# A change to a kernel

A Trainium2 kernel in raw Bass. Each change is traced through the code before it is run; then its result is given, and at the end why.

## The inputs

From the reference program:

~~~python
kernel_name = 'mk_metaformer_d2_conv_nchw512_r4_e0ccdc'
~~~

The reference program's inputs, by name, type and shape:

~~~text
x: float32 [16, 128, 24, 24]
L0_conv_codebook: float32 [1024]
L0_conv_bias: float32 [128]
L0_ffn_Wg: float32 [128, 8]
L0_ffn_W1: float32 [8, 128, 512]
L0_ffn_W2: float32 [8, 512, 128]
L1_conv_bias: float32 [128]
L1_conv_up_filter: float32 [12]
L1_conv_down_filter: float32 [12]
L1_ffn_router_w: float32 [128, 8]
L1_ffn_w1: float32 [8, 128, 256]
L1_ffn_w2: float32 [8, 256, 128]
L1_ffn_w3: float32 [8, 128, 256]
~~~

## The kernel

This version passes the check below. Parts that the changes do not touch are left out, as marked.

~~~python
from contextlib import ExitStack, contextmanager
import numpy as np
import concourse.bass as bass
from concourse import mybir
F32 = mybir.dt.float32
F32R = mybir.dt.float32r
I32 = mybir.dt.int32
U32 = mybir.dt.uint32
ALU = mybir.AluOpType
ACT = mybir.ActivationFunctionType
AX = mybir.AxisListType
P = 128
IMAGES, SIDE = 16, 24
# ... lines 14 to 16 left out
EXPERTS = 8
FF = 512
BLOCKS = 2 * TILES + EXPERTS
TABLE = BLOCKS + 8
REGION = TOKENS + P
SPARE = TABLE - 2 * TILES
PAY = 132
DEST, WEIGHT = P, P + 1
NORM_STEPS, PICK_STEPS, PLACE_STEPS = 3, 6, 4
# ... lines 26 to 33 left out
QT = 5
IG = 4
IMAGE_GROUPS = IMAGES // IG
GROUPS = IMAGE_GROUPS * QT
NC = IG * P
# ... lines 39 to 41 left out
UP = 58
PAIRS = UP // 2
PPX = 2 * UP
# ... lines 45 to 61 left out
def need(eng, sem, value, beat=None):
    if isinstance(value, int) and value <= 0:
        return
    eng.wait_ge(sem, value)
    if beat is not None:
        eng.sem_inc(beat, 1)
def last_user(n, ring, turn):
    return n - ring if n >= ring else max(m for m in range(turn) if m % ring == n) - turn
def groups(eng, step):
    for q in range(QT):
        step(0, q)
    with eng.Fori(1, IMAGE_GROUPS) as ig:
        for q in range(QT):
            step(ig, q)
def before(ig, q):
    if q:
        return ig, q - 1
    return None if isinstance(ig, int) and ig == 0 else (ig - 1, QT - 1)
# ... lines 80 to 82 left out
    def after(self, ins, beat=None):
        ins.then_inc(self.sem, 1)
        self.n += 1
        need(self.eng, self.sem, self.base + self.n, beat)
def conv0_phase(nc, io, x1d):
    with ExitStack() as ctx:
        sb = lambda n, s, d=F32: ctx.enter_context(nc.sbuf_tensor(n, s, d))
# ... lines 90 to 102 left out
        ps = [ctx.enter_context(nc.psum_tensor(f"c0_acc{i}", [P, 512], F32)) for i in range(4)]
        consts_in, x_in = sem("c0_consts_in"), [sem(f"c0_x_in{i}") for i in range(4)]
# ... lines 105 to 118 left out
        def _(sp):
            for q in range(4):
                sp.dma_start(x[:, q * Q:(q + 1) * Q, :], io["xh"][:, q * Q:(q + 1) * Q, :]).then_inc(x_in[q], 16)
            with sp.Fori(0, CIN // WRING) as it:
# ... lines 123 to 134 left out
        def _(act):
            for dst, name in ((bias[:], "bias0"), (mean_w[:], "mean_w"), (check[:], "check"), (osign[:], "osign")):
                act.dma_start(dst, io[name]).then_inc(consts_in, 16)
# ... lines 138 to 150 left out
        def _(pe):
            pe.wait_ge(consts_in, 64)
# ... lines 153 to 159 left out
            with pe.Fori(0, CIN // WRING) as it:
# ... lines 161 to 169 left out
        def _(dve):
            dve.sem_inc(acc_free, WRING)
            ch = Chain(dve, chain)
            dve.wait_ge(consts_in, 64)
            for q in range(4):
                cols = slice(q * Q, (q + 1) * Q)
                dve.wait_ge(x_in[q], 16)
                nc.vector.tensor_reduce(part[:, 0, cols], x[:, cols, :], AX.X, ALU.add).then_inc(sums, 1)
            for q in range(4):
                cols = slice(q * Q, (q + 1) * Q)
                dve.wait_ge(mean_ready, q + 1)
                for k in range(4):
                    c = slice(q * Q + k * SIDE, q * Q + (k + 1) * SIDE)
                    ins = nc.vector.tensor_tensor(
                        pad[:, :, 4 * q + k, HALO:HALO + SIDE].rearrange("p c w -> p w c"), x[:, c, :],
                        ps_stat[q][:, k * SIDE:(k + 1) * SIDE].unsqueeze(2).to_broadcast([P, SIDE, CIN]), ALU.subtract)
                ins.then_inc(centred, 1)
            for q in range(4):
                cols = slice(q * Q, (q + 1) * Q)
                dve.wait_ge(squared, q + 1)
                nc.vector.tensor_reduce(part[:, 1, cols], sq[:, cols, :], AX.X, ALU.add).then_inc(sums, 1)
            for q in range(4):
                cols = slice(q * Q, (q + 1) * Q)
                dve.wait_ge(mean_ready, 5 + q)
                nc.vector.tensor_scalar(rstd[:, cols], ps_stat[q][:, 0:Q], 1e-6, None, ALU.add).then_inc(var_ready, 1)
            for q in range(4):
                cols = slice(q * Q, (q + 1) * Q)
                dve.wait_ge(std_ready, q + 1)
                ch.after(nc.vector.reciprocal(rstd[:, cols], rstd[:, cols]))
                ch.after(nc.vector.tensor_tensor(rstd[:, cols], rstd[:, cols], check[:, 0, cols], ALU.mult))
                for k in range(4):
                    n = 4 * q + k
                    v = pad[:, :, n, HALO:HALO + SIDE]
                    ins = nc.vector.tensor_tensor(
                        v, v, rstd[:, n * SIDE:(n + 1) * SIDE].unsqueeze(1).to_broadcast([P, CIN, SIDE]), ALU.mult)
                ins.then_inc(normed, 1)
            base = ch.n
            with dve.Fori(0, CIN // WRING) as it:
                step = Chain(dve, chain, base + 2 * WRING * it)
                for s in range(WRING):
                    dve.wait_ge(acc_ready, WRING * it + s + 1)
                    ins = nc.vector.scalar_tensor_tensor(tmp[:, s % 2, :], ps[s][:, 0:NW], osign[:, s % 2:s % 2 + 1], check[:, 1, :],
                                                         ALU.mult, ALU.mult)
                    step.after(ins)
                    dve.sem_inc(acc_free, 1)
                    xr = x[:, :, bass.ds(WRING * it + s, 1)].rearrange("p n a -> p (n a)")
                    step.after(nc.vector.scalar_tensor_tensor(xr, tmp[:, s % 2, :], bias[:, bass.ds(WRING * it + s, 1)], xr,
                                                              ALU.add, ALU.add))
                    dve.sem_inc(x1_ready, 1)
class Routing:
    def __init__(self, nc, ctx):
        sb = lambda n, s, d=F32: ctx.enter_context(nc.sbuf_tensor(n, s, d))
        self.x = sb("x", [P, GROUPS, IG, P])
        self.ident = sb("ident", [P, P])
        self.before = sb("before", [P, P])
        self.ones = sb("ones", [P, P])
        self.blank = sb("blank", [P, EXPERTS, PAY])
        self.iota8 = sb("iota8", [P, CHOICES, EXPERTS])
        self.region = sb("region", [P, IG * EXPERTS])
        self.tail = sb("tail", [P, EXPERTS])
        self.block_no = sb("block_no", [1, TABLE, EXPERTS])
        self.dest = sb("dest", [P, GROUPS, CHOICES], I32)
        self.wg = sb("wg", [P, 2, EXPERTS])
        self.table = sb("table", [1, 2, TABLE], I32)
        self.gh = sb("gh", [P, N_UP * PPX], F32R)
        self.gl = sb("gl", [P, N_UP * PPX], F32R)
        self.down = sb("down", [P, N_DOWN * TPX])
class ExpertWeights:
    def __init__(self, nc, ctx, layer):
        sb = lambda n, d=F32: ctx.enter_context(nc.sbuf_tensor(f"{n}_{layer}", [P, EXPERTS * FF], d))
        self.w1h, self.w1l, self.w2 = sb("w1h", F32R), sb("w1l", F32R), sb("w2")
        self.w1f = self.w1l[:].bitcast(F32)
def weights_load(wt, eng, io, layer, w_in):
    k2 = FF // P if layer == 0 else FF // P // 2
    eng.dma_start(wt.w1f, io[f"w1_{layer}"].rearrange("p e f -> p (e f)")).then_inc(w_in, 16)
    eng.dma_start(wt.w2[:].rearrange("p (e k) -> p e k", e=EXPERTS)[:, :, 0:k2 * P],
                  io[f"w2_{layer}"].rearrange("p e c d -> p e (c d)")).then_inc(w_in, 16)
class Norm:
    def __init__(self, nc, ctx, sem, name, eps):
        sb = lambda n, s: ctx.enter_context(nc.sbuf_tensor(f"{name}_{n}", s, F32))
        self.nc, self.eps = nc, eps
        self.stats, self.mv = sb("stats", [P, IG, 6]), sb("mv", [P, IG, 2])
        self.rstd = sb("rstd", [P, IG])
        self.chain, self.beat = sem(f"{name}_chain"), sem(f"{name}_beat")
        self.var_ready, self.std_ready, self.applied = (sem(f"{name}_{n}") for n in ("var", "std", "applied"))
def norm_measure(m, dve, ig, q, x):
    nc, px, g = m.nc, pixels(q), QT * ig + q
    ch = Chain(dve, m.chain, NORM_STEPS * g)
    for t in range(IG):
        ins = nc.vector.bn_stats(m.stats[0:px, t, :], x[:, t, :])
    ch.after(ins, m.beat)
    for t in range(IG):
        ins = nc.vector.bn_aggr(m.mv[0:px, t, :], m.stats[0:px, t, :])
    ch.after(ins)
    nc.vector.tensor_scalar(m.rstd[0:px], m.mv[0:px, :, 1], m.eps, None, ALU.add).then_inc(m.var_ready, 1)
# ... lines 265 to 268 left out
def norm_scale(m, dve, ig, q):
    nc, px, g = m.nc, pixels(q), QT * ig + q
    ch = Chain(dve, m.chain, NORM_STEPS * g + 2)
    need(dve, m.std_ready, g + 1)
    ch.after(nc.vector.reciprocal(m.rstd[0:px], m.rstd[0:px]))
def norm_apply(m, dve, ig, q, out, x):
    px = pixels(q)
    for t in range(IG):
        ins = m.nc.vector.tensor_scalar(out[:, t, :], x[:, t, :], m.mv[0:px, t, 0:1], m.rstd[0:px, t:t + 1],
                                           ALU.subtract, ALU.mult)
    ins.then_inc(m.applied, 1)
class Router:
    def __init__(self, nc, ctx, sem, r, layer, xs):
        sb = lambda n, s, d=F32: ctx.enter_context(nc.sbuf_tensor(f"r{layer}_{n}", s, d))
        ps = lambda n: ctx.enter_context(nc.psum_tensor(f"r{layer}_ps_{n}", [P, 512], F32))
        self.nc, self.r, self.layer, self.xs = nc, r, layer, xs
        self.norm = Norm(nc, ctx, sem, f"ln{layer}", 1e-5)
        self.xn = sb("xn", [P, QT, 2, IG, PAY])
        self.xnt = sb("xnt", [P, IG, P])
        self.top, self.top_at = sb("top", [P, IG, 8]), sb("top_at", [P, IG, 8], U32)
        self.at, self.gap, self.ex, self.den = sb("at", [P, CHOICES]), sb("gap", [P, IG]), sb("ex", [P, IG]), sb("den", [P, IG])
        self.onehot, self.picked = sb("onehot", [P, IG, 2, EXPERTS]), sb("picked", [P, IG, EXPERTS])
        self.earlier = sb("earlier", [P, EXPERTS])
        self.group_sum = sb("group_sum", [P, EXPERTS])
        self.rank, self.prod = sb("rank", [P, IG * EXPERTS]), sb("prod", [P, IG, 2, EXPERTS])
# ... lines 294 to 300 stand in the diff
        (self.chain, self.pool_beat, self.xn_ready, self.turned, self.xnt_ready, self.logits_ready,
         self.picked_ready, self.gap_ready, self.exp_ready, self.rank_ready, self.slot_ready, self.counted,
         self.tail_ready, self.tails, self.cleared, self.dve_beat) = (
            sem(f"route_{n}") for n in ("chain", "pool_beat", "xn", "turned", "xnt", "logits", "picked", "gap", "exp",
                             "rank", "slot", "counted", "tail", "tails", "cleared", "dve_beat"))
def route_clear(ro, pool):
    ro.nc.gpsimd.memset(ro.xn[:], 0.0).then_inc(ro.cleared, 1)
    ro.nc.gpsimd.memset(ro.earlier[:], 0.0).then_inc(ro.cleared, 1)
def route_normalise(ro, dve, ig, q):
    px = pixels(q)
    if isinstance(ig, int) and ig == 0 and q == 0:
        dve.wait_ge(ro.cleared, 2)
    need(dve, ro.scattered[q], 16 * CHOICES * ig)
    ro.nc.vector.tensor_copy(
        ro.xn[0:px, q, :, :, DEST].bitcast(I32),
        ro.r.dest[0:px, bass.ds(QT * ig + q, 1), :].rearrange("p a (t k) -> p k (a t)", k=2))
    norm_apply(ro.norm, dve, ig, q, ro.xn[0:px, q, 0, :, 0:P],
                    ro.r.x[0:px, bass.ds(QT * ig + q, 1)].rearrange("p a t c -> p (a t) c"))
def route_copy_rows(ro, act, ig, q):
    px = pixels(q)
    need(act, ro.norm.applied, QT * ig + q + 1)
    ro.nc.scalar.activation(ro.xn[0:px, q, 1, :, 0:P], ro.xn[0:px, q, 0, :, 0:P], ACT.Copy).then_inc(ro.xn_ready, 1)
def route_turn(ro, pe, ig, q):
    px, g = pixels(q), QT * ig + q
    need(pe, ro.norm.applied, g + 1)
# ... lines 326 to 329 left out
def route_copy_turned(ro, act, ig, q):
# ... lines 331 to 333 left out
    ro.nc.scalar.activation(ro.xnt[:, :, 0:px], ro.ps_t[:].rearrange("p (t x) -> p t x", x=P)[:, :, 0:px], ACT.Copy
# ... lines 335 to 343 left out
def route_pick(ro, dve, ig, q):
    nc, px, g = ro.nc, pixels(q), QT * ig + q
    ch = Chain(dve, ro.chain, (PICK_STEPS + PLACE_STEPS) * g)
# ... lines 347 to 350 left out
    ch.after(ins, ro.dve_beat)
    for t in range(IG):
        ins = nc.vector.max_index(ro.top_at[0:px, t, :], ro.top[0:px, t, :], cols(t))
    nc.vector.tensor_tensor(ro.gap[0:px], ro.top[0:px, :, 1], ro.top[0:px, :, 0], ALU.subtract).then_inc(ro.gap_ready, 1)
    ch.after(ins)
    ch.after(nc.vector.tensor_copy(ro.at[0:px].rearrange("p (t k) -> p t k", k=2), ro.top_at[0:px, :, 0:2]))
    ch.after(nc.vector.tensor_tensor(ro.onehot[0:px].rearrange("p t k e -> p (t k) e"), ro.r.iota8[0:px],
                                     ro.at[0:px].unsqueeze(2).to_broadcast([px, CHOICES, EXPERTS]), ALU.is_equal))
    ch.after(nc.vector.tensor_tensor(ro.picked[0:px], ro.onehot[0:px, :, 0, :], ro.onehot[0:px, :, 1, :], ALU.add))
    dve.sem_inc(ro.picked_ready, 1)
    nc.vector.tensor_reduce(ro.group_sum[0:px], ro.picked[0:px].rearrange("p t e -> p e t"), AX.X, ALU.add
# ... lines 362 to 366 left out
def route_ranks(ro, pe, ig, q):
# ... lines 368 to 371 left out
    for t in range(IG - 1):
        nc.tensor.matmul(out(t + 1), ro.r.ones[0:px, 0:px],
                         ro.picked[0:px, t, :].unsqueeze(1).to_broadcast([px, IG - 1 - t, EXPERTS]), start=False, stop=False)
    nc.tensor.matmul(out(0), ro.r.ones[:, 0:px], ro.earlier[:].unsqueeze(1).to_broadcast([P, IG, EXPERTS]),
                     start=False, stop=True).then_inc(ro.rank_ready, 1)
def route_place(ro, dve, ig, q):
    nc, px, g = ro.nc, pixels(q), QT * ig + q
    ch = Chain(dve, ro.chain, (PICK_STEPS + PLACE_STEPS) * g + PICK_STEPS)
    need(dve, ro.exp_ready, g + 1)
    nc.vector.tensor_scalar(ro.den[0:px], ro.ex[0:px], 1.0, None, ALU.add)
    need(dve, ro.rank_ready, g + 1)
    need(dve, ro.chain, ch.base)
    nc.vector.tensor_tensor(ro.earlier[0:px], ro.earlier[0:px], ro.group_sum[0:px], ALU.add)
    ch.after(nc.vector.tensor_tensor(ro.rank[0:px], ro.ps_rank[0:px, 0:IG * EXPERTS], ro.r.region[0:px], ALU.add))
    nc.vector.reciprocal(ro.xn[0:px, q, 0, :, WEIGHT], ro.den[0:px])
    rank = ro.rank[0:px].rearrange("p (t e) -> p t e", e=EXPERTS).unsqueeze(2).to_broadcast([px, IG, 2, EXPERTS])
    ch.after(nc.vector.tensor_tensor(ro.prod[0:px], ro.onehot[0:px], rank, ALU.mult))
    nc.vector.tensor_tensor(ro.xn[0:px, q, 1, :, WEIGHT], ro.ex[0:px], ro.xn[0:px, q, 0, :, WEIGHT], ALU.mult)
    ch.after(nc.vector.tensor_reduce(ro.slot_f[0:px], ro.prod[0:px].rearrange("p t k e -> p (t k) e"), AX.X, ALU.add))
    need(dve, ro.scattered[q], 16 * CHOICES * ig)
    ch.after(nc.vector.tensor_copy(ro.slot[0:px, q], ro.slot_f[0:px]))
    dve.sem_inc(ro.slot_ready, 1)
def route_scatter(ro, pool, ig, q):
    px, g = pixels(q), QT * ig + q
    need(pool, ro.xn_ready, g + 1, ro.pool_beat)
    need(pool, ro.slot_ready, g + 1, ro.pool_beat)
    for t in range(IG):
        for k in range(2):
            c = 2 * t + k
            ro.nc.gpsimd.indirect_dma_start(ro.xs, bass.IndirectOffsetOnAxis(ap=ro.slot[0:px, q, c:c + 1], axis=0),
                                              ro.xn[0:px, q, k, t, :], None).then_inc(ro.scattered[q], 16)
def route_count_all(ro, pe):
    pe.wait_ge(ro.chain, (PICK_STEPS + PLACE_STEPS) * GROUPS)
    ro.nc.tensor.matmul(ro.ps_rank[:, 0:EXPERTS], ro.r.ones[:], ro.earlier[:], start=True, stop=True
                          ).then_inc(ro.counted, 1)
def route_make_table(ro, dve):
    nc, r = ro.nc, ro.r
    ch = Chain(dve, ro.chain, (PICK_STEPS + PLACE_STEPS) * GROUPS)
    dve.wait_ge(ro.counted, 1)
    ch.after(nc.vector.tensor_copy(ro.count[:], ro.ps_rank[:, 0:EXPERTS]))
    nc.vector.tensor_tensor(ro.tail_i[:], ro.count[:], r.tail[:], ALU.add).then_inc(ro.tail_ready, 1)
    ch.after(nc.vector.tensor_scalar(ro.nblk_i[:], ro.count[:], float(P - 1), None, ALU.add))
    ch.after(nc.vector.tensor_scalar(ro.nblk_i[:], ro.nblk_i[:], 7, None, ALU.arith_shift_right))
    ch.after(nc.vector.tensor_copy(ro.nblk[:], ro.nblk_i[:]))
    ch.after(nc.vector.tensor_copy(ro.upto[:, 0:1], ro.nblk[:, 0:1]))
    for e in range(1, EXPERTS):
# ... lines 418 to 427 stand in the diff
    nc.vector.tensor_copy(r.table[:, 0, :], t_f[:])
    ch.after(nc.vector.tensor_scalar(t_e[:], t_e[:], float(EXPERTS - 1), None, ALU.min))
    n, shift = TABLE, 1
    while shift < 8:
        n -= shift
        ch.after(nc.vector.scalar_tensor_tensor(t_e[:, 0:n], t_e[:, shift:shift + n], float(EXPERTS ** shift), t_e[:, 0:n],
                                                ALU.mult, ALU.add))
        shift *= 2
    nc.vector.tensor_copy(r.table[:, 1, 0:n], t_e[:, 0:n])
def route_scatter_tails(ro, pool):
    pool.wait_ge(ro.tail_ready, 1)
    for e in range(EXPERTS):
        ro.nc.gpsimd.indirect_dma_start(ro.xs, bass.IndirectOffsetOnAxis(ap=ro.tail_i[:, e:e + 1], axis=0),
                                          ro.r.blank[:, e, :], None).then_inc(ro.tails, 16)
    for q in range(QT):
        pool.wait_ge(ro.scattered[q], 16 * CHOICES * IMAGE_GROUPS)
    pool.wait_ge(ro.tails, 16 * EXPERTS)
def route0_phase(nc, io, r, wt, xs, src):
    with ExitStack() as ctx:
        sem = ctx.enter_context(stage_semaphores(nc, "r0_"))
        ro = Router(nc, ctx, sem, r, 0, xs)
        fa, fb = (ctx.enter_context(nc.sbuf_tensor(n, [P, N_UP * PPX], F32)) for n in ("factor_a", "factor_b"))
        down_b = ctx.enter_context(nc.sbuf_tensor("down_b", [P, N_DOWN * TPX], F32))
        x_in = [sem(f"x_in{q}") for q in range(QT)]
        consts_in, blank_in, init, w_in, w_split, factors_in, g_ready, gh_ready, blank_out = (
            sem(n) for n in ("consts_in", "blank_in", "init", "w_in", "w_split", "factors_in", "g", "gh", "blank_out"))
        block = ctx.enter_context(nc.Block())
        LAST = (IMAGE_GROUPS - 1, QT - 1)
        @block.sync
        def _(sp):
            def load(ig, q):
                px = pixels(q)
                need(sp, ro.norm.applied, QT * (ig - 1) + q + 1)
                sp.dma_start(r.x[0:px, bass.ds(QT * ig + q, 1)].rearrange("p a t c -> p (a t) c"), tile_of(src, ig, q)
                             ).then_inc(x_in[q], 16)
            groups(sp, load)
            for dst, name in ((fa, "up_a"), (fb, "up_b"), (r.down, "down_a"), (down_b, "down_b")):
                sp.dma_start(dst[:], io[name].rearrange("p m k -> p (m k)")).then_inc(factors_in, 16)
            weights_load(wt, sp, io, 0, w_in)
        @block.scalar
        def _(act):
            for dst, name in ((r.ident[:], "ident"), (r.before[:], "before"), (r.region[:], "region"), (r.tail[:], "tail"),
                              (r.wg[:, 0, :], "wg0"), (r.wg[:, 1, :], "wg1")):
                act.dma_start(dst, io[name]).then_inc(consts_in, 16)
            act.dma_start(r.iota8[:].rearrange("p a e -> p (a e)"), io["iota8"]).then_inc(consts_in, 16)
            act.dma_start(r.block_no[:].rearrange("p a e -> p (a e)"), io["block_no"]).then_inc(consts_in, 16)
            act.dma_start(r.dest[:], io["dest"]).then_inc(consts_in, 16)
            act.dma_start(r.blank[:].rearrange("p e c -> p (e c)"), io["blank"]).then_inc(blank_in, 16)
            act.dma_start(xs[EXPERTS * REGION:, :], io["blank_rows"]).then_inc(blank_out, 16)
            def step(ig, q):
                last = before(ig, q)
                if last:
                    route_exponent(ro, act, *last)
                norm_root(ro.norm, act, ig, q)
                route_copy_rows(ro, act, ig, q)
                route_copy_turned(ro, act, ig, q)
            groups(act, step)
            route_exponent(ro, act, *LAST)
            act.wait_ge(g_ready, 1)
            nc.scalar.activation(r.gh[:], fa[:], ACT.Copy).then_inc(gh_ready, 1)
            act.wait_ge(w_in, 32)
            nc.scalar.activation(wt.w1h[:], wt.w1f, ACT.Copy).then_inc(w_split, 1)
            act.wait_ge(blank_out, 16)
        @block.gpsimd
        def _(pool):
            nc.gpsimd.memset(r.ones[:], 1.0).then_inc(init, 1)
            route_clear(ro, pool)
            groups(pool, lambda ig, q: route_scatter(ro, pool, ig, q))
            pool.wait_ge(blank_in, 16)
            route_scatter_tails(ro, pool)
        @block.tensor
        def _(pe):
            pe.wait_ge(consts_in, 16 * 9)
            pe.wait_ge(init, 1)
            def step(ig, q):
                last = before(ig, q)
                if last:
                    route_ranks(ro, pe, *last)
# ... lines 506 to 511 left out
        def _(dve):
            dve.wait_ge(consts_in, 16 * 9)
            def step(ig, q):
                last = before(ig, q)
                if last:
                    route_pick(ro, dve, *last)
# ... lines 518 to 521 left out
                if last:
                    route_place(ro, dve, *last)
# ... lines 524 to 528 left out
            nc.vector.scalar_tensor_tensor(fa[:], fa[:], 4.0, fb[:], ALU.mult, ALU.mult).then_inc(g_ready, 1)
            nc.vector.tensor_tensor(r.down[:], r.down[:], down_b[:], ALU.mult)
            dve.wait_ge(gh_ready, 1)
            nc.vector.tensor_tensor(r.gl[:], fa[:], r.gh[:].bitcast(F32), ALU.subtract)
            dve.wait_ge(w_split, 1)
            nc.vector.tensor_tensor(wt.w1l[:], wt.w1f, wt.w1h[:].bitcast(F32), ALU.subtract)
def expert_phase(nc, r, wt, layer, xs, ys):
    chunks = FF // P if layer == 0 else FF // P // 2
    HID = chunks * P
    with ExitStack() as ctx:
        sb = lambda n, s, d=F32: ctx.enter_context(nc.sbuf_tensor(f"e{layer}_{n}", s, d))
        sem = ctx.enter_context(stage_semaphores(nc, f"e{layer}_"))
        ps = lambda n: [ctx.enter_context(nc.psum_tensor(f"e{layer}_ps_{n}{i}", [P, 512], F32)) for i in range(2)]
        U, AHEAD = 8, 7
# ... lines 543 to 547 left out
        ps_x, ps_h, ps_ht, ps_y = ps("x"), ps("h"), ps("ht"), ps("y")
# ... lines 549 to 555 left out
        def steps(eng, step):
            for s in range(U):
                step(0, s, True)
            with eng.Fori(1, STEPS) as it:
# ... lines 560 to 562 left out
        def _(sp):
# ... lines 564 to 569 left out
            for s in range(AHEAD):
                load(s, s, False)
            def step(it, s, first):
                b = U * it + s
                load(b + AHEAD, (s + AHEAD) % U, not first or s + AHEAD >= U)
            steps(sp, step)
            for s in range(U):
                sp.wait_ge(x_in[s], 16 * (STEPS + (1 if s < AHEAD else 0)))
# ... lines 578 to 588 left out
        def _(pe):
# ... lines 590 to 614 left out
            def second_product(b, s, w, early):
# ... lines 616 to 618 left out
                for c in range(chunks):
                    ins = nc.tensor.matmul(ps_y[s % 2][:, 0:P], ht[:, s % 2, c * P:(c + 1) * P],
# ... lines 621 to 651 left out
        def _(act):
# ... lines 653 to 663 left out
            def answer(b, s):
                act.wait_ge(y_done, b + 1)
                nc.scalar.activation(y[:, s % U, :], ps_y[s % 2][:, 0:P], ACT.Copy,
# ... lines 667 to 677 left out
        def _(dve):
            def split(b, s, turn_no, early):
# ... lines 680 to 683 left out
                if not isinstance(turn_no, int) or turn_no:
# ... lines 685 to 689 left out
                nc.vector.tensor_tensor(xl[:, i, :], ps_x[i][:, 0:P], xh[:, i, :].bitcast(F32), ALU.subtract
                                        ).then_inc(x_split, 1)
            def gate_product(b, s, early):
# ... lines 693 to 696 left out
                nc.vector.tensor_tensor(h[:, i, :], gate[:, i, :], ps_h[i][:, HID:2 * HID], ALU.mult
# ... lines 698 to 714 left out
                gate_product(BLOCKS + 1, U + 1, False)
class Answers:
    def __init__(self, nc, ctx, sem, r, ys, ring):
        self.nc, self.r, self.ring = nc, r, ring
        self.places = ys[0:ANSWERS].rearrange("(g p n) c -> p g (n c)", p=TPX, n=CHOICES)
        self.y = ctx.enter_context(nc.sbuf_tensor(f"answers_{ring}", [P, ring, IG, 2, P], F32))
        self.y_in = [sem(f"y_in{i}") for i in range(ring)]
        self.half, self.added, self.beat = sem("half"), sem("added"), sem("add_beat")
def answers_load(an, sp, ig, q):
    px, s = pixels(q), q % an.ring
    need(sp, an.added, QT * ig + last_user(q, an.ring, QT) + 1)
    sp.dma_start(an.y[0:px, s].rearrange("p t k c -> p (t k c)"),
                 an.places[0:px, bass.ds(QT * ig + q, 1), :].rearrange("p a n -> p (a n)")).then_inc(an.y_in[s], 16)
def answers_add(an, eng, vector, ig, q):
    px, s, g = pixels(q), q % an.ring, QT * ig + q
    per_turn = len(range(s, QT, an.ring))
    x = an.r.x[0:px, bass.ds(g, 1)].rearrange("p a t c -> p (a t) c")
    need(eng, an.y_in[s], 16 * (per_turn * ig + q // an.ring + 1), an.beat)
    vector.tensor_tensor(x, x, an.y[0:px, s, :, 0, :], ALU.add).then_inc(an.half, 1)
    need(eng, an.half, g + 1, an.beat)
    vector.tensor_tensor(x, x, an.y[0:px, s, :, 1, :], ALU.add).then_inc(an.added, 1)
def conv1_phase(nc, io, r, wt, xs, ys):
    with ExitStack() as ctx:
        sb = lambda n, s, d=F32: ctx.enter_context(nc.sbuf_tensor(f"c1_{n}", s, d))
        sem = ctx.enter_context(stage_semaphores(nc, "c1_"))
# ... lines 740 to 756 stand in the diff
        DOWN = [last_pair(q) + LAG for q in range(QT)]
        after = lambda n: [s + n for s in DOWN]
        block = ctx.enter_context(nc.Block())
        def due(it, n, steps):
            found = [(it - s // PAIRS, q) for q, s in enumerate(steps) if s % PAIRS == n]
            return [(ig, q) for ig, q in found if not isinstance(ig, int) or 0 <= ig < IMAGE_GROUPS]
        def pair(it, n):
            ig, p = it + n // PAIRS, n % PAIRS
            return [(ig, p)] if not isinstance(ig, int) or 0 <= ig < IMAGE_GROUPS else []
        def turns(eng, step):
            def turn(it):
                for n in range(PAIRS):
                    step(it, n)
            turn(-1)
            turn(0)
            with eng.Fori(1, IMAGE_GROUPS - 1) as it:
                turn(it)
            turn(IMAGE_GROUPS - 1)
            turn(IMAGE_GROUPS)
        @block.sync
        def _(sp):
            sp.wait_ge(xf_clear, 1)
            for i in range(2):
                sp.dma_start(xf[TPX:TPX + 1, i], io["bias1"]).then_inc(bias_in, 16)
            for q in range(2):
                answers_load(an, sp, 0, q)
            weights_load(wt, sp, io, 1, w_in)
            for q in range(2, QT):
                answers_load(an, sp, 0, q)
            with sp.Fori(1, IMAGE_GROUPS) as ig:
                for q in range(QT):
                    answers_load(an, sp, ig, q)
        @block.gpsimd
# ... lines 790 to 806 stand in the diff
            def three(out, wcols, k, mv_h, mv_l, start, stop):
                for n, (w, v) in enumerate(((r.gl, mv_h), (r.gh, mv_l), (r.gh, mv_h))):
                    ins = nc.tensor.matmul(out, w[0:k, wcols], v, start=start and n == 0, stop=stop and n == 2)
                return ins
            def up(ig, p):
                t, rho = divmod(p, ROWS)
                if rho == 0 and t < QT:
                    need(pe, xl_ready, QT * ig + t + 1)
                need(pe, y_copied, PAIRS * ig + last_user(p, 2, PAIRS) + 1)
                parts = []
                if t >= 1:
                    parts.append((2 * ROWS + rho, TPX + 1, t - 1) if t == QT else (rho, TPX, t - 1))
                if t < QT:
                    parts.append((ROWS + rho, TPX + 1, t))
                for j, (m, k, q) in enumerate(parts):
                    ins = three(ps_y[p % 2][0:PPX, :], up_w(m), k, xh[0:k, q, :], xl[0:k, q, :], j == 0, j == len(parts) - 1)
                ins.then_inc(y_raw, 1)
            def down(ig, p):
                need(pe, y_clip, PAIRS * ig + p + 1)
                t, rho = divmod(p, ROWS)
                for q, m in ((t - 1, ROWS + rho), (t, rho)):
                    if not 0 <= q < QT:
                        continue
                    rows = pixels(q)
                    if p == ROWS * q:
                        need(pe, z_added, QT * ig + last_user(q, 3, QT) + 1)
                    ins = nc.tensor.matmul(ps_z[q % 3][0:rows, :], r.down[0:PPX, m * TPX:m * TPX + rows], c[0:PPX, p % R, :],
                                           start=p == ROWS * q, stop=p == last_pair(q))
                ins.then_inc(down_done, 1)
            def step(it, n):
                for ig, p in pair(it, n):
                    up(ig, p)
                for ig, p in pair(it, n - LAG):
                    down(ig, p)
                for ig, q in due(it, n, after(4)):
                    route_turn(ro, pe, ig, q)
                for ig, q in due(it, n, after(6)):
                    route_logits(ro, pe, ig, q)
                for ig, q in due(it, n, after(8)):
                    route_ranks(ro, pe, ig, q)
            pe.wait_ge(bias_split, 1)
            turns(pe, step)
            route_count_all(ro, pe)
        @block.scalar
        def _(act):
            act.wait_ge(bias_in, 32)
            for q in range(QT):
                ins = nc.scalar.activation(xh[:, q], xf[:, 0], ACT.Copy)
            ins.then_inc(bias_high, 1)
            def high_x(ig, q):
                px = pixels(q)
                need(act, lnc.applied, QT * ig + q + 1)
                need(act, y_raw, PAIRS * (ig - 1) + last_pair(q) + 1)
# ... lines 860 to 867 stand in the diff
                for ig, q in due(it, n, HIGH):
                    high_x(ig, q)
                for ig, q in due(it, n, ROOT):
                    norm_root(lnc, act, ig, q)
                for ig, q in due(it, n, after(2)):
                    norm_root(ro.norm, act, ig, q)
                for ig, q in due(it, n, after(4)):
                    route_copy_rows(ro, act, ig, q)
                for ig, q in due(it, n, after(5)):
                    route_copy_turned(ro, act, ig, q)
                for ig, q in due(it, n, after(8)):
                    route_exponent(ro, act, ig, q)
            turns(act, step)
            act.wait_ge(w_in, 32)
            nc.scalar.activation(wt.w1h[:], wt.w1f, ACT.Copy).then_inc(w_split, 1)
        @block.vector
        def _(dve):
            dve.wait_ge(bias_high, 1)
            for q in range(QT):
                ins = nc.vector.tensor_tensor(xl[:, q], xf[:, 0], xh[:, q].bitcast(F32), ALU.subtract)
            ins.then_inc(bias_split, 1)
            def measure(ig, q):
                g = QT * ig + q
                need(dve, an.added, g + 1, lnc.beat)
                norm_measure(lnc, dve, ig, q, r.x[0:pixels(q), bass.ds(g, 1)].rearrange("p a t c -> p (a t) c"))
            def normalise(ig, q):
                px = pixels(q)
                need(dve, xl_ready, QT * ig + last_user(q, 2, QT) + 1)
                if isinstance(ig, int) and ig == 0 and q < 2:
                    dve.wait_ge(bias_split, 1)
                x = r.x[0:px, bass.ds(QT * ig + q, 1)].rearrange("p a t c -> p (a t) c")
                norm_apply(lnc, dve, ig, q, xf[0:px, q % 2].rearrange("p (t c) -> p t c", c=P), x)
            def low_x(ig, q):
                px = pixels(q)
                need(dve, xh_ready, QT * ig + q + 1)
                nc.vector.tensor_tensor(xl[0:px, q], xf[0:px, q % 2], xh[0:px, q].bitcast(F32), ALU.subtract
                                        ).then_inc(xl_ready, 1)
            def leaky(ig, p):
# ... lines 906 to 912 stand in the diff
                                        ).then_inc(y_clip, 1)
            def sum_z(ig, q):
                px, g = pixels(q), QT * ig + q
                need(dve, down_done, PAIRS * ig + last_pair(q) + 1)
                x = r.x[0:px, bass.ds(g, 1)].rearrange("p a t c -> p (a t c)")
                nc.vector.scalar_tensor_tensor(x, ps_z[q % 3][0:px, :], GAIN, x, ALU.mult, ALU.add).then_inc(z_added, 1)
                need(dve, z_added, g + 1, ro.norm.beat)
                norm_measure(ro.norm, dve, ig, q, r.x[0:px, bass.ds(g, 1)].rearrange("p a t c -> p (a t) c"))
            def step(it, n):
                for ig, p in pair(it, n):
                    leaky(ig, p)
                for ig, q in due(it, n, SCALE):
                    norm_scale(lnc, dve, ig, q)
                    normalise(ig, q)
                for ig, q in due(it, n, after(3)):
                    norm_scale(ro.norm, dve, ig, q)
                    route_normalise(ro, dve, ig, q)
                for ig, q in due(it, n, SPLIT):
                    low_x(ig, q)
                for ig, q in due(it, n, MEASURE):
                    measure(ig, q)
                for ig, q in due(it, n, after(1)):
                    sum_z(ig, q)
                for ig, q in due(it, n, after(7)):
                    route_pick(ro, dve, ig, q)
# ... lines 938 to 942 left out
            nc.vector.tensor_tensor(wt.w1l[:], wt.w1f, wt.w1h[:].bitcast(F32), ALU.subtract)
def combine_phase(nc, r, ys, out):
    with ExitStack() as ctx:
        sem = ctx.enter_context(stage_semaphores(nc, "m_"))
        an = Answers(nc, ctx, sem, r, ys, QT)
# ... lines 948 to 950 left out
        def _(sp):
            groups(sp, lambda ig, q: answers_load(an, sp, ig, q))
        @block.vector
        def _(dve):
            groups(dve, lambda ig, q: answers_add(an, dve, nc.vector, ig, q))
        @block.scalar
        def _(act):
            def store(ig, q):
                need(act, an.added, QT * ig + q + 1)
# ... lines 960 to 963 left out
def host_layouts(a):
    f32 = np.float32
    x = np.asarray(a["x"])
    io = {}
    xh = np.zeros((CGS, RPAD, IMAGES, SIDE, CIN), f32)
    xh[:, :SIDE] = x.reshape(IMAGES, CGS, CIN, SIDE, SIDE).transpose(1, 3, 0, 4, 2)
    io["xh"] = xh.reshape(P, NW, CIN)
    c = np.arange(P).reshape(P, 1, 1)
    kh, kw = np.arange(TAPS).reshape(1, TAPS, 1), np.arange(TAPS).reshape(1, 1, TAPS)
    idx = (c * 1337 + kh * 7919 + kw * 2971 + 3 * 104729) % 1024
    taps = np.asarray(a["L0_conv_codebook"])[idx].reshape(CGS, CIN, TAPS, TAPS)
    w0 = np.zeros((CIN, CGS, RPAD, TAPS, CGS, RPAD), f32)
    for ho in range(SIDE):
        for hi in range(max(0, ho - HALO), min(SIDE, ho + HALO + 1)):
            for g in range(CGS):
                w0[:, g, hi, :, g, ho] = taps[g, :, hi - ho + HALO, :]
    io["w0"] = w0.reshape(CIN, P, KLEN)
    b = np.asarray(a["L0_conv_bias"]).reshape(CGS, 1, CIN)
    io["bias0"] = np.ascontiguousarray(np.broadcast_to(b, (CGS, RPAD, CIN))).reshape(P, CIN)
    row = np.arange(P) % RPAD
    io["mean_w"] = ((row[:, None] == row[None, :]) & (row < SIDE)[:, None] & (row < SIDE)[None, :]).astype(f32) / f32(P)
    col = np.arange(NW) % SIDE
    io["check"] = np.stack([1.0 - 2.0 * ((row[:, None] + col) % 2), 1.0 - 2.0 * (col % 2) + 0 * row[:, None]], 1).astype(f32)
    sgn = 1.0 - 2.0 * (row % 2)
    io["osign"] = np.stack([-sgn, sgn], 1).astype(f32)
    io["wg0"] = np.asarray(a["L0_ffn_Wg"])
    io["wg1"] = np.asarray(a["L1_ffn_router_w"])
    io["w1_0"] = np.asarray(a["L0_ffn_W1"]).transpose(1, 0, 2)
    io["w2_0"] = np.asarray(a["L0_ffn_W2"]).reshape(EXPERTS, 4, P, P).transpose(2, 0, 1, 3)
    io["w1_1"] = np.concatenate([np.asarray(a["L1_ffn_w1"]), np.asarray(a["L1_ffn_w3"])], 2).transpose(1, 0, 2)
    io["w2_1"] = np.asarray(a["L1_ffn_w2"]).reshape(EXPERTS, 2, P, P).transpose(2, 0, 1, 3)
    p = np.arange(P)
    io["ident"] = np.eye(P, dtype=f32)
    io["before"] = (p[:, None] < p[None, :]).astype(f32)
    io["iota8"] = np.broadcast_to(np.arange(EXPERTS, dtype=f32), (P, IG, 2, EXPERTS)).reshape(P, CHOICES * EXPERTS)
    io["region"] = np.broadcast_to(np.arange(EXPERTS, dtype=f32) * REGION, (P, IG, EXPERTS)).reshape(P, IG * EXPERTS)
    io["tail"] = (np.arange(EXPERTS, dtype=f32) * REGION + p[:, None]).astype(f32)
    io["block_no"] = np.broadcast_to(np.arange(TABLE, dtype=f32)[:, None], (TABLE, EXPERTS)).reshape(1, TABLE * EXPERTS)
    io["dest"] = (np.arange(GROUPS)[:, None] * TPX * CHOICES + p[:, None, None] * CHOICES + np.arange(CHOICES)).astype(np.int32)
    blank = np.zeros((EXPERTS + SPARE, P, PAY), np.int32)
    blank[:, :, DEST] = ANSWERS + np.arange((EXPERTS + SPARE) * P).reshape(EXPERTS + SPARE, P)
    io["blank"] = blank[:EXPERTS].transpose(1, 0, 2).reshape(P, EXPERTS * PAY).view(np.float32)
    io["blank_rows"] = blank[EXPERTS:].reshape(SPARE * P, PAY).view(np.float32)
    fu, fd = np.asarray(a["L1_conv_up_filter"]), np.asarray(a["L1_conv_down_filter"])
    h, w = np.arange(P) // SIDE, np.arange(P) % SIDE
    e, j = np.arange(PPX) // UP, np.arange(PPX) % UP
    pix = (np.arange(P) < TPX)[:, None]
    fa, fb = np.zeros((P, N_UP, PPX), f32), np.zeros((P, N_UP, PPX), f32)
    mats = [(s, r, s == 1) for s in range(2) for r in range(ROWS)] + [(0, r, True) for r in range(4)]
    for m, (s, r, with_bias) in enumerate(mats):
        d = (ROWS if s == 0 else 0) + r - h[:, None]
        kr, kc = 2 * d + e[None, :], j[None, :] - 2 * w[:, None]
        fa[:, m] = np.where(pix & (kr >= 0) & (kr < FIR), fu[np.clip(kr, 0, FIR - 1)], 0)
        fb[:, m] = np.where(pix & (kc >= 0) & (kc < FIR), fu[np.clip(kc, 0, FIR - 1)], 0)
        if with_bias:
            fa[TPX, m], fb[TPX, m] = 1.0, 0.25
    io["up_a"], io["up_b"] = fa, fb
    e, j = np.arange(P) // UP, np.arange(P) % UP
    h, w = np.arange(TPX) // SIDE, np.arange(TPX) % SIDE
    pix = (np.arange(P) < PPX)[:, None]
    fa, fb = np.zeros((P, N_DOWN, TPX), f32), np.zeros((P, N_DOWN, TPX), f32)
    for m in range(N_DOWN):
        kr, kc = 2 * (m - h[None, :]) + e[:, None], j[:, None] - 2 * w[None, :]
        fa[:, m] = np.where(pix & (kr >= 0) & (kr < FIR), fd[np.clip(FIR - 1 - kr, 0, FIR - 1)], 0)
        fb[:, m] = np.where(pix & (kc >= 0) & (kc < FIR), fd[np.clip(FIR - 1 - kc, 0, FIR - 1)], 0)
    io["down_a"], io["down_b"] = fa, fb
    io["bias1"] = np.ascontiguousarray(np.broadcast_to(np.asarray(a["L1_conv_bias"]), (1, IG, P))).reshape(1, NC)
# ... lines 1031 to 1047 left out
def kernel(**inputs):
# ... lines 1049 to 1052 left out
    io = {k[3:]: nc.dram_tensor(k, v.shape, mybir.dt.from_np(v.dtype), kind="ExternalInput").ap() for k, v in arrays.items()}
# ... lines 1054 to 1056 left out
    return got.reshape(IMAGES, SIDE, SIDE, P).transpose(0, 3, 1, 2)
~~~

## The check

Each version is built for the chip and then run in the instruction-level simulator with its race detector on. The run must end, and the outputs must be finite and agree with the reference within bounds. A version can fail by a data race, a semaphore race, a deadlock, NaN or inf, wrong values, a read of memory that it has not written, or a refusal by the build. The simulator fills memory that was never written with NaN and refuses most reads of bytes that still belong to an earlier tile.

## Change 1, to the kernel above

~~~diff
--- before.py
+++ after.py
@@ -294,7 +294,7 @@
         self.slot_f, self.slot = sb("slot_f", [P, CHOICES]), sb("slot", [P, QT, CHOICES], I32)
         self.count, self.tail_i = sb("count", [P, EXPERTS]), sb("tail_i", [P, EXPERTS], I32)
         self.nblk_i, self.nblk, self.upto = sb("nblk_i", [P, EXPERTS], I32), sb("nblk", [P, EXPERTS]), sb("upto", [P, EXPERTS])
-        self.passed, self.passed_n = sb("passed", [1, TABLE, EXPERTS]), sb("passed_n", [1, TABLE, EXPERTS])
+        self.passed = sb("passed", [1, TABLE, EXPERTS])
         self.t_e, self.t_prev, self.t_j, self.t_f = (sb(f"tab{i}", [1, TABLE]) for i in range(4))
         self.ps_t, self.ps_l, self.ps_rank = ps("t"), ps("l"), ps("rank")
         self.scattered = [sem(f"scattered{q}") for q in range(QT)]
@@ -418,10 +418,10 @@
         ch.after(nc.vector.tensor_tensor(ro.upto[:, e:e + 1], ro.upto[:, e - 1:e], ro.nblk[:, e:e + 1], ALU.add))
     wide = lambda v: v[0:1, :].unsqueeze(1).to_broadcast([1, TABLE, EXPERTS])
     ch.after(nc.vector.tensor_tensor(ro.passed[:], r.block_no[:], wide(ro.upto), ALU.is_ge))
-    ch.after(nc.vector.tensor_tensor(ro.passed_n[:], ro.passed[:], wide(ro.nblk), ALU.mult))
     t_e, t_prev, t_j, t_f = ro.t_e, ro.t_prev, ro.t_j, ro.t_f
     ch.after(nc.vector.tensor_reduce(t_e[:], ro.passed[:], AX.X, ALU.add))
-    ch.after(nc.vector.tensor_reduce(t_prev[:], ro.passed_n[:], AX.X, ALU.add))
+    ch.after(nc.vector.tensor_tensor(ro.passed[:], ro.passed[:], wide(ro.nblk), ALU.mult))
+    ch.after(nc.vector.tensor_reduce(t_prev[:], ro.passed[:], AX.X, ALU.add))
     ch.after(nc.vector.tensor_tensor(t_j[:], r.block_no[:, :, 0], t_prev[:], ALU.subtract))
     ch.after(nc.vector.tensor_scalar(t_j[:], t_j[:], float(P), None, ALU.mult))
     ch.after(nc.vector.scalar_tensor_tensor(t_f[:], t_e[:], float(REGION), t_j[:], ALU.mult, ALU.add))
@@ -740,17 +740,18 @@
         ro = Router(nc, ctx, sem, r, 1, xs)
         an = Answers(nc, ctx, sem, r, ys, 2)
         lnc = Norm(nc, ctx, sem, "lnc", 1e-6)
-        R = 3
+        R = 9
         xf = sb("xf", [P, 2, NC])
         xh, xl = sb("xh", [P, QT, NC], F32R), sb("xl", [P, QT, NC], F32R)
-        a, c = sb("a", [P, R, NC]), sb("c", [P, R, NC])
+        a, c = sb("a", [P, 3, NC]), sb("c", [P, R, NC])
         ps_y = [ctx.enter_context(nc.psum_tensor(f"c1_py{i}", [P, 512], F32)) for i in range(2)]
         ps_z = [ctx.enter_context(nc.psum_tensor(f"c1_pz{i}", [P, 512], F32)) for i in range(3)]
         (xf_clear, bias_in, bias_high, bias_split, xh_ready, xl_ready, y_raw, y_copied, y_leaky, y_clip, down_done,
          z_added, w_in, w_split) = (
             sem(n) for n in ("xf_clear", "bias_in", "bias_high", "bias_split", "xh", "xl", "y_raw", "y_copied", "y_leaky", "y_clip",
                              "down_done", "z_added", "w_in", "w_split"))
-        LAG = 3
+        AHEAD = 7
+        LAG = 8
         up_w = lambda m: slice(m * PPX, (m + 1) * PPX)
         last_pair = lambda q: min(ROWS * q + 2 * ROWS - 1, PAIRS - 1)
         MEASURE, ROOT, SCALE, HIGH, SPLIT = ([ROWS * q - n for q in range(QT)] for n in (8, 6, 5, 4, 3))
@@ -790,17 +791,20 @@
         def _(pool):
             nc.gpsimd.memset(xf[:], 0.0).then_inc(xf_clear, 1)
             route_clear(ro, pool)
-            def turn(ig, last):
+            def add(ig, q):
+                if not isinstance(ig, int) or ig < IMAGE_GROUPS:
+                    answers_add(an, pool, nc.gpsimd, ig, q)
+            def turn(ig):
                 for q in range(QT):
-                    if not last:
-                        answers_add(an, pool, nc.gpsimd, ig + 1, q)
+                    add(ig + (q + AHEAD) // QT, (q + AHEAD) % QT)
                     route_scatter(ro, pool, ig, q)
-            for q in range(QT):
-                answers_add(an, pool, nc.gpsimd, 0, q)
-            turn(0, False)
-            with pool.Fori(1, IMAGE_GROUPS - 1) as ig:
-                turn(ig, False)
-            turn(IMAGE_GROUPS - 1, True)
+            for n in range(AHEAD):
+                add(n // QT, n % QT)
+            turn(0)
+            with pool.Fori(1, IMAGE_GROUPS - 2) as ig:
+                turn(ig)
+            turn(IMAGE_GROUPS - 2)
+            turn(IMAGE_GROUPS - 1)
             route_scatter_tails(ro, pool)
         @block.tensor
         def _(pe):
@@ -860,8 +864,8 @@
                 nc.scalar.activation(xh[0:px, q], xf[0:px, q % 2], ACT.Copy).then_inc(xh_ready, 1)
             def copy_y(ig, p):
                 need(act, y_raw, PAIRS * ig + p + 1)
-                need(act, y_leaky, PAIRS * ig + last_user(p, R, PAIRS) + 1)
-                nc.scalar.activation(a[0:PPX, p % R, :], ps_y[p % 2][0:PPX, :], ACT.Copy).then_inc(y_copied, 1)
+                need(act, y_leaky, PAIRS * ig + last_user(p, 3, PAIRS) + 1)
+                nc.scalar.activation(a[0:PPX, p % 3, :], ps_y[p % 2][0:PPX, :], ACT.Copy).then_inc(y_copied, 1)
             def step(it, n):
                 for ig, p in pair(it, n):
                     copy_y(ig, p)
@@ -906,7 +910,7 @@
                 i, clamp = PAIRS * ig + p, 256.0 / GAIN
                 need(dve, y_copied, i + 1)
                 need(dve, down_done, PAIRS * ig + last_user(p, R, PAIRS) + 1)
-                nc.vector.scalar_tensor_tensor(c[0:PPX, p % R, :], a[0:PPX, p % R, :], 0.2, a[0:PPX, p % R, :],
+                nc.vector.scalar_tensor_tensor(c[0:PPX, p % R, :], a[0:PPX, p % 3, :], 0.2, a[0:PPX, p % 3, :],
                                                ALU.mult, ALU.max).then_inc(y_leaky, 1)
                 need(dve, y_leaky, i + 1)
                 nc.vector.tensor_scalar(c[0:PPX, p % R, :], c[0:PPX, p % R, :], clamp, -clamp, ALU.min, ALU.max
~~~

### Trace

1. The hunks, in order.
   - Router init: `passed_n` goes; `passed` stays.
   - `route_make_table`: the multiply by `ro.nblk` now writes `ro.passed` in place, after the `t_e` reduction.
   - `conv1_phase` setup: `R` 3 to 9, `a` fixed at 3 slots, `c` at 9 slots, `AHEAD = 7`, `LAG` 3 to 8 (which moves `DOWN` and every `after(n)`).
   - Pool: `answers_add` runs 7 tiles ahead; Fori is now (1, 2), and two turns are peeled.
   - `copy_y`: ring 3 for `a` and its `y_leaky` wait.
   - `leaky`: writes `c[p % 9]`, reads `a[p % 3]`; `down_done` wait keeps `R`, now 9.

2. Table. Does the in-place multiply overwrite what `t_e` still needs? `ch.after(nc.vector.tensor_reduce(t_e[:], ro.passed[:], AX.X, ALU.add))` increments the chain and waits before the multiply is issued. The multiply also has `ch.after`, so the second reduction reads the product. Input and output of the multiply have the same pattern. The number of chain steps is unchanged: one removed, one added. This closes.

3. Space. IMAGES*SIDE*SIDE = 9216 tokens makes 72 tiles, taking `TOKENS` and `TILES` in their plain sense, and `TABLE` = 160.
   - `passed_n` frees 160*8*4 = 5120 bytes; `c` grows by 6*2048 = 12288. Net 7168.
   - Routing: x 40960, three squares 1536, blank 4224, iota8 256, region 128, tail 32, block_no 5120, dest 640, wg 64, table 1280, gh and gl 2*6496 = 12992, down 4800. Sum 72032.
   - One layer of weights: 49152. Running total 121184.
   - Router: xn 21120, xnt 2048, passed 5120, tabs 2560, small tensors about 1520, norm 144. Sum 32512.
   - lnc 144, answers 8192, xf 4096, xh and xl 20480, a 6144, c 18432. Sum 57488.
   - Total 211184, against the roughly 208 KiB = 212992 usable that the Trainium skill's SBUF page gives. It fits by about 1,600 bytes if one layer of weights is live; their lifetimes are in left-out lines.

4. Pool turns, with IMAGE_GROUPS = 4 and QT = 5. The prologue adds (0,0) to (0,4), (1,0), (1,1). turn(0) adds (1,2), (1,3), (1,4), (2,0), (2,1). The Fori trip ig = 1 adds (2,2) to (3,1). turn(2) adds (3,2), (3,3), (3,4), then (4,0) and (4,1), which `ig < IMAGE_GROUPS` drops. turn(3) adds none. All 20 are added once and in order, matching `need(eng, an.half, g + 1, an.beat)`.
   Can `measure` starve behind a scatter? The geometry gives ROWS = 5 (five tiles cover 24 rows with a tile below 128 pixels). `measure` of (1,3) is at global step 29 + 7 = 36, and its add follows scatter (0,0). That scatter needs the place work near step 17 + 8 = 25. This is earlier, so no cycle arises here.

5. Schedule shift. `last_pair` is 9, 14, 19, 24, 28, so `DOWN` is 17, 22, 27, 32, 36. after(8) ends at 44, and 44 // 29 = 1, which the final turn(4) covers with ig = 3. The last downs are n - 8 for n up to 7 in turn(4), also covered. For `ps_z`, tile 0 of the next turn starts at step 29 + 8 = 37, after sum_z of tile 3 at 33. This part closes.

6. Ring of `a`. `copy_y(ig, p)` waits for `last_user(p, 3, 29)`: p = 0 gives 27 - 29 = -2, p = 1 gives -1, p = 2 gives 26 - 29 = -3, p = 3 gives 0. It is the true previous occupant each time. No overwrite.

7. Ring of `c` within a turn. `leaky(ig, p)` with p >= 9 waits for down p - 9, which PE issues at step p - 9 + 8 = p - 1. For p = 9 that is down 0 at step 8. Fine. The first turn's p = 0 to 8 resolve to values at or below zero and are skipped by `need`.

8. Ring of `c` at the wrap. 29 is not a multiple of 9. `last_user(0, 9, 29)` = 27 - 29 = -2, because 27 % 9 = 0. So `leaky(1, 0)` waits `down_done >= 29 - 2 + 1 = 28`, meaning down (0, 27) finished. When does PE issue that? `for ig, p in pair(it, n - LAG)` with it = 1, n = 6 gives n - 8 = -2, hence ig = 0, p = 27. So it comes at step 6 of turn 1, after `up(1, 6)`. Can PE reach that point while DVE sits in `leaky(1, 0)`?

9. Follow PE in turn 1.
   - `up` waits `need(pe, y_copied, PAIRS * ig + last_user(p, 2, PAIRS) + 1)`. p = 2 needs copy 0, p = 3 copy 1, p = 4 copy 2, p = 5 copy 3 (29 + 3 + 1 = 33).
   - `copy_y(1, 3)` waits `y_leaky >= 29 + 0 + 1 = 30`, which is leaky (1, 0) completed.
   - `leaky(1, 0)` waits for `down_done >= 28`.
   - PE stands in `up(1, 5)`. The last down it issued was at n = 4: n - 8 = -4, pair (0, 25). So `down_done` is at most 26.
   
   The chain is up (1,5) -> copy (1,3) -> leaky (1,0) -> down (0,27) -> PE program order behind up (1,5). It closes on itself.

10. Can any party escape? `step` on PE runs the `up` loop before the `down` loop, so neither down (0,26) nor (0,27) is reachable. ACT issues `copy_y` in pair order, and its slot for pair 3 is `a[0]`, held by pair 0. DVE's only increments of `y_leaky` are in `leaky`, in order. No other printed line increments `down_done`. The waits are exact, with no slack from timing, so the cycle occurs on every schedule.

11. Compare the former numbers. With R = 3 and LAG = 3, leaky (1,0) also waited for down (0,27), but that was issued at n = 1 after up (1,1), which needs only copy of pair 27 in the former turn. leaky (1,1) waits for down (0,28), issued at n = 2 after up (1,2), which needs copy 0, and that copy needs leaky (0,27) and up (1,0). No cycle existed; raising LAG to 8 while the wrap distance stays 2 creates it.

12. Weighing. The table rewrite, pool lookahead and rings show no race, and nothing there should fail earlier. Space is tight but sums below the limit. The wrap of `c` stops PE, ACT and DVE early in the second image group of conv1, certain on every schedule. The forecast is a hang there.

Verdict before the run: it deadlocks (chance of passing: 3 in 100).

### Result

The version deadlocked.

~~~text
DeadlockException: Deadlock detected!
simulate(): machine quiescent with 27 timeline(s) still parked — deadlock:
  Core 0: DVE waits for PE, PE waits for DVE.
  The program has branches, so an instruction said to be still to come may never run.
  Core 0: DVE is stuck at I-7340 (TensorScalarPtr, kernel.py:913): c1_down_done (Sem146) is 23 and must be >= 28. PE I-5460 (Matmult, kernel.py:837) adds 1 on each pass of its loop, and PE is stuck in that loop at I-5477; 65 more instructions would add to it.
  Core 0: PE is stuck at I-5477 (Matmult, kernel.py:371): c1_route_picked (Sem116) is 1 and must be >= 2. DVE I-7427 (EventSemaphore, just before kernel.py:361) w
~~~

## Trying a fix

Step 8 found it: `leaky(1, 0)` needs `c1_down_done` 28. PE stops earlier than step 9 says, in `route_ranks` (0, 1), with 23: `c1_route_picked` 2 comes from DVE's `route_pick` behind that `leaky`. The repair must space `c` reuse by at least `LAG` - 1 pairs, wrap included.

~~~diff
--- before.py
+++ after.py
@@ -753,4 +753,6 @@
         AHEAD = 7
         LAG = 8
+        c_slot = lambda p: p % (R - 2) if p < PAIRS - 2 else p - PAIRS + R
+        c_last = lambda p: max(m for m in range(-PAIRS, p) if c_slot(m % PAIRS) == c_slot(p))
         up_w = lambda m: slice(m * PPX, (m + 1) * PPX)
         last_pair = lambda q: min(ROWS * q + 2 * ROWS - 1, PAIRS - 1)
@@ -835,5 +837,5 @@
                     if p == ROWS * q:
                         need(pe, z_added, QT * ig + last_user(q, 3, QT) + 1)
-                    ins = nc.tensor.matmul(ps_z[q % 3][0:rows, :], r.down[0:PPX, m * TPX:m * TPX + rows], c[0:PPX, p % R, :],
+                    ins = nc.tensor.matmul(ps_z[q % 3][0:rows, :], r.down[0:PPX, m * TPX:m * TPX + rows], c[0:PPX, c_slot(p), :],
                                            start=p == ROWS * q, stop=p == last_pair(q))
                 ins.then_inc(down_done, 1)
@@ -910,9 +912,9 @@
                 i, clamp = PAIRS * ig + p, 256.0 / GAIN
                 need(dve, y_copied, i + 1)
-                need(dve, down_done, PAIRS * ig + last_user(p, R, PAIRS) + 1)
-                nc.vector.scalar_tensor_tensor(c[0:PPX, p % R, :], a[0:PPX, p % 3, :], 0.2, a[0:PPX, p % 3, :],
+                need(dve, down_done, PAIRS * ig + c_last(p) + 1)
+                nc.vector.scalar_tensor_tensor(c[0:PPX, c_slot(p), :], a[0:PPX, p % 3, :], 0.2, a[0:PPX, p % 3, :],
                                                ALU.mult, ALU.max).then_inc(y_leaky, 1)
                 need(dve, y_leaky, i + 1)
-                nc.vector.tensor_scalar(c[0:PPX, p % R, :], c[0:PPX, p % R, :], clamp, -clamp, ALU.min, ALU.max
+                nc.vector.tensor_scalar(c[0:PPX, c_slot(p), :], c[0:PPX, c_slot(p), :], clamp, -clamp, ALU.min, ALU.max
                                         ).then_inc(y_clip, 1)
             def sum_z(ig, q):
~~~

Pairs 0 to 26 cycle through seven slots; 27 and 28 own one each. Reuse is seven pairs apart in a turn and eight at the wrap, so `leaky` at step p needs at most the down of PE step p + 1. Everything PE needs before it comes from DVE steps up to p - 1. `R`, `LAG` and the space total stay. The risk is a tighter wait in left-out lines, or a hidden fault in the router or Pool schedule. Chance of passing: 85 in 100.

The patched version passed the check.

The run confirms that the conv1 phase ends and that values agree; the patched version was not run on a chip. The patch cures the fault and keeps `LAG` and the space. It gives up reuse nine pairs apart within a turn. "eight at the wrap" is false for slot 6, whose pair 20 is followed by pair 6, 15 later; pairs 27 and 28 recur after 29. The claim on DVE steps leans partly on left-out lines. A spacing of `LAG` - 1 is enough in the printed order of calls; the "must" before the patch is too strict, as a `leaky` whose DVE step has neither `route_normalise` nor `route_pick` after it could do with less.

## Why change 1 failed

The rule that decides the case is in the code: a wait must not need work that another engine has queued behind something that depends on the waiting instruction or on work behind it on its engine. PE runs `down` before the route calls of its own step, but behind those of every earlier step, and DVE runs `leaky` ahead of `route_pick`.

Before the change, `leaky` (1,0) had the same wait, and `LAG = 3` put down (0,27) at PE step 30, ahead of that step's route calls. A chip would hang on the same waits, by the code; not run.

The trace in hindsight. Step 8 decided it: its wait and its place for down (0,27) hold.

Step 9 is false in where PE stops. "PE stands in `up(1, 5)`. The last down it issued was at n = 4": it stands in `route_ranks` for (0,1) at n = 1, and its last down is (0,22). Step 9's `a`-ring cycle through ACT holds by its own arithmetic, but lies behind that stop and was not reached.

Step 5 placed the moved route calls without testing their waits against `leaky`.

Steps 3 and 4 leaned on left-out lines (weight lifetimes, geometry, where `route_place` runs). The first run confirms that the build fitted, and its count agrees with ROWS = 5. The patched version passed with the table rewrite and the Pool turns unchanged, though no run tested either alone.

To carry over. When a ring's depth or a pipeline lag changes, compute each slot's previous user, at the wrap too where the loop's length is not a multiple of the ring. Find the step that issues its release, and check that no wait on that engine up to there, routing calls included, needs work behind the waiter.
